# Embedding lookups, pairwise dot-product interactions and a three-layer top MLP

A Trainium2 kernel in raw Bass, and a series of changes to it. Each change is traced through the code, then its result is given.

The sync engine loads ids, table pieces, bottom outputs and weights, while gpsimd gathers rows of the larger tables by indirect DMA into the `X` ring. The ten smallest tables are split by scalar and vector into two `fp32r` parts in `tab`, and tensor looks them up by multiplying with one-hot matrices that vector builds in `onehot`, except that four of them are gathered instead for tiles 0, 1, 8 and 9. Tensor transposes gathered rows into `xt_ps`; scalar moves these, the lookup results and the bottom output into `XT`, from which `gram` forms the dot products of each sample. Vector transposes and folds the products into 351 pairs per sample, and `layer1`, `layer2` and `layer3` compute the MLP in the jobs of `JOBS`, pairs of tiles and then the last two tiles singly. Every handover between engines is ordered by a counting semaphore, and each engine's program order fixes which counts it can post before it waits.

## The inputs

The reference program's inputs, by name, type and shape:

~~~text
r_bottom_output: float32 [2048, 128]
ids: int32 [2048, 26]
tbl_0: float32 [1250, 128]
tbl_1: float32 [12500, 128]
tbl_2: float32 [1250, 128]
tbl_3: float32 [12500, 128]
tbl_4: float32 [125000, 128]
tbl_5: float32 [1250, 128]
tbl_6: float32 [1000, 128]
tbl_7: float32 [1250, 128]
tbl_8: float32 [12500, 128]
tbl_9: float32 [1250, 128]
tbl_10: float32 [12500, 128]
tbl_11: float32 [12500, 128]
tbl_12: float32 [1250, 128]
tbl_13: float32 [12500, 128]
tbl_14: float32 [1000, 128]
tbl_15: float32 [12500, 128]
tbl_16: float32 [12500, 128]
tbl_17: float32 [1000, 128]
tbl_18: float32 [1250, 128]
tbl_19: float32 [1250, 128]
tbl_20: float32 [1000, 128]
tbl_21: float32 [1000, 128]
tbl_22: float32 [1250, 128]
tbl_23: float32 [1250, 128]
tbl_24: float32 [1250, 128]
tbl_25: float32 [1250, 128]
W_top1: float32 [479, 512]
b_top1: float32 [512]
W_top2: float32 [512, 256]
b_top2: float32 [256]
W_top3: float32 [256, 1]
~~~

## The kernel

This version passes the check below.

~~~python
import concourse.bass as bass
import numpy as np
from concourse import mybir
from contextlib import ExitStack
P = 128
BATCH = 2048
TILES = BATCH // P
D = 128
TABLES = 26
SLOTS = TABLES + 1
PAD = 32
NG = SLOTS - 1
HALF = SLOTS // 2
PAIRS = SLOTS * (SLOTS - 1) // 2
N1, N2 = 512, 256
C1 = N1 // P
PARTS = 2
ALWAYS = 16
SOMETIMES = 4
HOT = TABLES - ALWAYS
HOT_BASE = HOT - SOMETIMES
FOUR = 4
BLOCKS = P // PAD
TILE_COLUMNS = BLOCKS * (1 + ALWAYS // FOUR)
BOTTOM_SLOT = ALWAYS + SOMETIMES
ROWS = 128
RING = 7
XTILES = 4
WIDE = 2 * P
STAGES = 5
ONEHOTS = 5
BOTTOMS = 6
PIECE_MAX = 4
RUNS = 2
GROUPS_PER_BANK = 16
CHUNKS = [min(P, PAIRS - P * c) for c in range(-(-PAIRS // P))]
GROUPS = TILES // 2
HOTS = [HOT_BASE, HOT, HOT, HOT, HOT_BASE, HOT, HOT, HOT]
FIRST = [sum(HOTS[:n]) for n in range(GROUPS + 1)]
LOOKUPS = [(n, u) for n in range(GROUPS) for u in range(HOTS[n])]
UNITS = []
for _t in range(TILES):
    if HOTS[_t // 2] == HOT_BASE:
        UNITS.append((_t, None))
    UNITS += [(_t, _j) for _j in range(BLOCKS)]
UNITS_OF = {b: [n for n, (t, j) in enumerate(UNITS) if BLOCKS * t + (j or 0) == b] for b in range(TILES * BLOCKS)}
JOBS = [(2 * m, 2 * m + 1) for m in range(GROUPS - 1)] + [(TILES - 2,), (TILES - 1,)]
JOB_OF = {t: (g, tiles.index(t)) for g, tiles in enumerate(JOBS) for t in tiles}
def hot_slot(u):
    return BOTTOM_SLOT + 1 + u if u < HOT_BASE else ALWAYS + u - HOT_BASE
def pieces(chunks):
    count = -(-chunks // PIECE_MAX)
    return [-(-chunks * h // count) for h in range(count + 1)]
def pick(rows):
    order = sorted(range(TABLES), key=lambda f: (rows[f], f))
    return order[:HOT], sorted(order[HOT:])
def features(hot, gathered):
    return [1 + f for f in gathered + hot[HOT_BASE:]] + [0] + [1 + f for f in hot[:HOT_BASE]]
def pair_row(a, b):
    f, g = min(a, b), max(a, b)
    return f * SLOTS - f * (f + 1) // 2 + g - f - 1
def folded_pairs():
    out = []
    for e in range(HALF, HALF + PAIRS):
        r, c = e // NG, e % NG
        if c >= HALF - r:
            out.append((HALF - r, c + 1))
        else:
            out.append((HALF + r, HALF + 1 + r + c))
    return out
def build(nc, table, rows_in, hot_ids, hot_tables, bottom_t, w1, b1, w2, row_vecs, out):
    fp32, fp32r, i16, i32 = mybir.dt.float32, mybir.dt.float32r, mybir.dt.int16, mybir.dt.int32
    ALU = mybir.AluOpType
    ACT = mybir.ActivationFunctionType
    HC = [t.shape[1] // D for t in hot_tables]
    HC_MAX = max(HC)
    PIECE = [pieces(c) for c in HC]
    FIRST_PIECE = [sum(len(p) - 1 for p in PIECE[:u]) for u in range(HOT + 1)]
    PIECE_OF = [(u, h) for u in range(HOT) for h in range(len(PIECE[u]) - 1)]
    ASKED = [(i, u, h) for i, (n, u) in enumerate(LOOKUPS) for h in range(len(PIECE[u]) - 1)]
    ASKED_AT = {(i, h): p for p, (i, u, h) in enumerate(ASKED)}
    PRODUCTS = [[PARTS * sum(HC[:u]) for u in range(h + 1)] for h in HOTS]
    SLICES = RUNS * BLOCKS * 2
    with ExitStack() as ctx:
        def sb(name, shape, dt=fp32):
            return ctx.enter_context(nc.sbuf_tensor(name, shape, dt))
        def ps(name, shape, dt=fp32):
            return ctx.enter_context(nc.psum_tensor(name, shape, dt))
        def sem(name):
            return ctx.enter_context(nc.semaphore(name))
        ident = sb("ident", [P, P])
        rows_sb = sb("rows_sb", [P, (TILES + 1) * TILE_COLUMNS], i32)
        idx = rows_sb[:, 0:TILES * TILE_COLUMNS]
        X = sb("X", [P, RING, BLOCKS, D])
        XT = sb("XT", [P, XTILES, P, SLOTS])
        ids_wide = sb("ids_wide", [ROWS, HOT, WIDE], i16)
        row_number = sb("row_number", [P, HC_MAX], i16)
        row_value = sb("row_value", [P, HC_MAX])
        stage_sb = sb("stage_sb", [ROWS, STAGES * PIECE_MAX * D])
        stage = [stage_sb[:, PIECE_MAX * D * s:PIECE_MAX * D * (s + 1)] for s in range(STAGES)]
        tab = [sb(f"tab{u}", [ROWS, PARTS, HC[u] * D], fp32r) for u in range(HOT)]
        onehot = [sb(f"onehot{s}", [ROWS, PIECE_MAX, WIDE], fp32r) for s in range(ONEHOTS)]
        bottomT = sb("bottomT", [P, BOTTOMS, P])
        Z = sb("Z", [P, NG, PAD])
        folded = sb("folded", [P, HALF + 1, NG])
        fill_mask = sb("fill_mask", [P, HALF - 1, HALF - 1])
        w1_sb = sb("w1_sb", [P, len(CHUNKS) + 1, N1])
        w2_sb = sb("w2_sb", [P, C1, N2])
        b1_sb = sb("b1_sb", [P, C1])
        vec_sb = sb("vec_sb", [P, 2, N2])
        h1T = stage_sb[:, 0:C1 * 2 * P].rearrange("p (c s) -> p c s", c=C1)
        zt_at = [C1 * 2 * P + len(CHUNKS) * 2 * P * s for s in range(3)]
        ZT = [stage_sb[:, zt_at[s]:zt_at[s + 1]].rearrange("p (c t s) -> p c t s", t=2, s=P) for s in range(2)]
        h2 = sb("h2", [P, N2])
        y = sb("y", [P, TILES])
        xt_ps = ps("xt_ps", [P, 512])
        gram_ps = ps("gram_ps", [P, 2, 512])
        hot_ps = [ps(f"hot_ps{b}", [P, 512]) for b in range(2)]
        zt_ps = ps("zt_ps", [P, 512])
        h2_ps = ps("h2_ps", [P, 512])
        h1_ps = ps("h1_ps", [P, 512])
        rows_loaded = sem("rows_loaded")
        idx_ready = sem("idx_ready")
        gathered = [sem(f"gathered{g}") for g in range(RING)]
        ids_low_in = sem("ids_low_in")
        ids_high_in = sem("ids_high_in")
        stage_in = [sem(f"stage_in{s}") for s in range(STAGES)]
        bottom_in = [sem(f"bottom_in{s}") for s in range(BOTTOMS // 2)]
        w1_in = sem("w1_in")
        w2_in = sem("w2_in")
        b1_in = sem("b1_in")
        vecs_in = sem("vecs_in")
        ident_zero = sem("ident_zero")
        ident_ready = sem("ident_ready")
        mask_ones = sem("mask_ones")
        mask_ready = sem("mask_ready")
        rows_counted = sem("rows_counted")
        row_values = sem("row_values")
        pads_zero = sem("pads_zero")
        part0 = sem("part0")
        part1 = sem("part1")
        onehot_ready = sem("onehot_ready")
        piece_used = sem("piece_used")
        hot_full = sem("hot_full")
        hot_placed = sem("hot_placed")
        bottom_placed = sem("bottom_placed")
        xt_full = sem("xt_full")
        xt_moved = sem("xt_moved")
        gram_full = sem("gram_full")
        z_ready = sem("z_ready")
        folded_high = sem("folded_high")
        folded_all = sem("folded_all")
        zt_full = sem("zt_full")
        zt_moved = sem("zt_moved")
        h1_full = sem("h1_full")
        h1_moved = sem("h1_moved")
        h2_full = sem("h2_full")
        h2_moved = sem("h2_moved")
        prod_done = sem("prod_done")
        y_out = sem("y_out")
        block = ctx.enter_context(nc.Block())
        def wait(eng, s, value):
            if value > 0:
                eng.wait_ge(s, value)
        def h1_bank(g, c):
            if g < len(JOBS) - 1:
                return h1_ps[:, 2 * P * (c % 2):2 * P * (c % 2) + P * len(JOBS[g])]
            return (h1_ps, xt_ps, hot_ps[0], hot_ps[1])[c][:, 0:P]
        def slice_of(b, begin=0, end=RUNS):
            n = b // (2 * BLOCKS) + 1
            if n == GROUPS:
                return n, 0, 0
            at = RUNS * (b % (2 * BLOCKS))
            return n, PRODUCTS[n][-1] * (at + begin) // SLICES, PRODUCTS[n][-1] * (at + end) // SLICES
        def ended(b):
            n, low, high = slice_of(b)
            return [FIRST[n] + u for u in range(HOTS[n % GROUPS]) if low < PRODUCTS[n % GROUPS][u + 1] <= high]
        def pieces_ended(b):
            n, low, high = slice_of(b)
            return [ASKED_AT[FIRST[n] + u, h] for u in range(HOTS[n % GROUPS]) for h in range(len(PIECE[u]) - 1)
                    if low < PRODUCTS[n % GROUPS][u] + PARTS * PIECE[u][h + 1] <= high]
        def is_last(p):
            i, u, h = ASKED[p]
            return h == len(PIECE[u]) - 2
        def wait_bottom(eng, t):
            eng.wait_ge(bottom_in[t // 2 % 3], 16 * (t // BOTTOMS + 1))
        @block.sync
        def _(sp):
            LOW = HOT // 2
            def load_low_ids(n):
                if n > 0:
                    sp.wait_ge(onehot_ready, ASKED_AT[FIRST[n - 1] + LOW, 0])
                sp.dma_start(ids_wide[:, 0:LOW, :], hot_ids[n:n + 1, 0:LOW, :].to_broadcast([ROWS, LOW, WIDE])
                             ).then_inc(ids_low_in, 16)
            def load_high_ids(n):
                wait(sp, onehot_ready, ASKED_AT[FIRST[n], 0])
                sp.dma_start(ids_wide[:, LOW:HOTS[n], :],
                             hot_ids[n:n + 1, LOW:HOTS[n], :].to_broadcast([ROWS, HOTS[n] - LOW, WIDE])
                             ).then_inc(ids_high_in, 16)
            def load_piece(q):
                u, h = PIECE_OF[q]
                begin, end = PIECE[u][h], PIECE[u][h + 1]
                wait(sp, part1, q - STAGES + 1)
                sp.dma_start(stage[q % STAGES][:, 0:D * (end - begin)], hot_tables[u][:, D * begin:D * end]
                             ).then_inc(stage_in[q % STAGES], 16)
            def load_bottom(k):
                slot = k % (BOTTOMS // 2)
                if k >= BOTTOMS // 2:
                    sp.wait_ge(h1_full, C1 * (k - BOTTOMS // 2 + 1))
                    sp.wait_ge(bottom_placed, 2 * (k - BOTTOMS // 2 + 1))
                sp.dma_start(bottomT[:, 2 * slot:2 * slot + 2, :], bottom_t[:, 2 * k:2 * k + 2, :]
                             ).then_inc(bottom_in[slot], 16)
            sp.dma_start(rows_sb[:], rows_in).then_inc(rows_loaded, 16)
            load_piece(0)
            load_low_ids(0)
            for q in range(1, STAGES):
                load_piece(q)
            load_high_ids(0)
            for q in range(STAGES, FIRST_PIECE[HOT_BASE]):
                load_piece(q)
            sp.dma_start(b1_sb[:], b1).then_inc(b1_in, 16)
            load_bottom(0)
            load_low_ids(1)
            for q in range(FIRST_PIECE[HOT_BASE], FIRST_PIECE[HOT_BASE + 1]):
                load_piece(q)
            load_high_ids(1)
            for q in range(FIRST_PIECE[HOT_BASE + 1], FIRST_PIECE[HOT]):
                load_piece(q)
            load_bottom(1)
            load_bottom(2)
            sp.dma_start(w1_sb[:], w1).then_inc(w1_in, 16)
            sp.dma_start(w2_sb[:], w2).then_inc(w2_in, 16)
            sp.dma_start(vec_sb[:], row_vecs.to_broadcast([P, 2, N2])).then_inc(vecs_in, 16)
            for n in range(2, GROUPS):
                load_low_ids(n)
                load_high_ids(n)
                if n >= BOTTOMS // 2:
                    load_bottom(n)
            sp.wait_ge(prod_done, TILES)
            sp.dma_start(out, y[:]).then_inc(y_out, 16)
            sp.wait_ge(y_out, 16)
        @block.gpsimd
        def _(pool):
            pool.memset(ident[:], 0.0).then_inc(ident_zero, 1)
            pool.wait_ge(ident_zero, 1)
            pool.affine_select(out=ident[:], in_=ident[:], compare_op=ALU.not_equal, fill=1.0, base=0,
                               pattern=[[-1, P]], channel_multiplier=1).then_inc(ident_ready, 1)
            pool.iota(row_number[:], pattern=[[ROWS, HC_MAX]], base=0, channel_multiplier=1
                      ).then_inc(rows_counted, 1)
            pool.memset(fill_mask[:], 1.0).then_inc(mask_ones, 1)
            pool.wait_ge(mask_ones, 1)
            pool.affine_select(out=fill_mask[:], in_=fill_mask[:], compare_op=ALU.is_ge, fill=0.0,
                               base=HALF - 2, pattern=[[-1, HALF - 1], [-1, HALF - 1]], channel_multiplier=0
                               ).then_inc(mask_ready, 1)
            pool.wait_ge(idx_ready, 1)
            for n, (t, j) in enumerate(UNITS):
                wait(pool, xt_full, n - RING + 1)
                for k in range(FOUR):
                    column = TILE_COLUMNS * t + (k if j is None else BLOCKS + FOUR * j + k)
                    pool.indirect_dma_start(X[:, n % RING, k, :], None, table,
                                            bass.IndirectOffsetOnAxis(idx[:, column:column + 1], 0)
                                            ).then_inc(gathered[n % RING], 16)
        @block.tensor
        def _(pe):
            def transposes(n):
                pe.wait_ge(gathered[n % RING], 16 * FOUR * (n // RING + 1))
                wait(pe, xt_moved, n)
                for k in range(FOUR):
                    mm = pe.transpose(xt_ps[:, P * k:P * (k + 1)], X[:, n % RING, k, :], ident[:])
                mm.then_inc(xt_full, 1)
            def gram(b, run):
                t, j = b // BLOCKS, b % BLOCKS
                if run == 0:
                    pe.wait_ge(xt_moved, UNITS_OF[b][-1] + 1)
                    if j == 0:
                        pe.wait_ge(hot_placed, FIRST[t // 2 + 1])
                        pe.wait_ge(bottom_placed, t + 1)
                        wait(pe, z_ready, t)
                count = PAD // RUNS
                for pos in range(PAD * j + count * run, PAD * j + count * (run + 1)):
                    group, q = pos // 4, pos % 4
                    at = NG * (group % GROUPS_PER_BANK)
                    sample = XT[:, t % XTILES, pos, :]
                    mm = pe.matmul(gram_ps[PAD * q:PAD * q + SLOTS, group // GROUPS_PER_BANK, at:at + NG],
                                   sample, sample[:, 1:SLOTS], start=True, stop=True)
                if run == RUNS - 1:
                    mm.then_inc(gram_full, 1)
            def lookups(n, begin, end):
                for at in range(begin, end):
                    u = sum(1 for p in PRODUCTS[n][1:] if p <= at)
                    i = FIRST[n] + u
                    c, part = (at - PRODUCTS[n][u]) // PARTS, (at - PRODUCTS[n][u]) % PARTS
                    if at == PRODUCTS[n][u]:
                        wait(pe, hot_placed, i - 1)
                    h = sum(1 for begin in PIECE[u][1:] if begin <= c)
                    p = ASKED_AT[i, h]
                    if part == 0 and c == PIECE[u][h]:
                        if n < 2:
                            pe.wait_ge(part0, FIRST_PIECE[u] + h + 1)
                            pe.wait_ge(part1, FIRST_PIECE[u] + h + 1)
                        pe.wait_ge(onehot_ready, p + 1)
                    mm = pe.matmul(hot_ps[i % 2][:, 0:WIDE], tab[u][:, part, D * c:D * (c + 1)],
                                   onehot[p % ONEHOTS][:, c - PIECE[u][h], :],
                                   start=(c == 0 and part == 0), stop=(c == HC[u] - 1 and part == PARTS - 1))
                    if at + 1 == PRODUCTS[n][u + 1]:
                        mm.then_inc(hot_full, 1)
                    elif part == PARTS - 1 and c + 1 == PIECE[u][h + 1]:
                        mm.then_inc(piece_used, 1)
            def lookup_run(b, run):
                n, low, high = slice_of(b, run, run + 1)
                lookups(n, low, high)
            def z_transposes(t):
                pe.wait_ge(folded_all, t + 1)
                wait(pe, zt_moved, t)
                pairs = folded[:].rearrange("p r c -> p (r c)")[:, HALF:HALF + PAIRS]
                for c, k in enumerate(CHUNKS):
                    mm = pe.transpose(zt_ps[0:k, P * c:P * (c + 1)], pairs[:, P * c:P * c + k], ident[:])
                mm.then_inc(zt_full, 1)
            def layer1(g, c):
                tiles = JOBS[g]
                count = len(tiles)
                if c == 0:
                    if g == 0:
                        pe.wait_ge(w1_in, 16)
                    pe.wait_ge(zt_moved, tiles[-1] + 1)
                    wait_bottom(pe, tiles[0])
                if g == len(JOBS) - 1:
                    pe.wait_ge(h1_moved, C1 * g)
                    pe.wait_ge(xt_moved, len(UNITS))
                    pe.wait_ge(hot_placed, len(LOOKUPS))
                elif c % 2 == 0:
                    wait(pe, h1_moved, C1 * g + c)
                bottom = tiles[0] % BOTTOMS
                pe.matmul(h1_bank(g, c), w1_sb[:, len(CHUNKS), P * c:P * (c + 1)],
                          bottomT[:, bottom:bottom + count, :], start=True, stop=False)
                for j, k in enumerate(CHUNKS):
                    mm = pe.matmul(h1_bank(g, c), w1_sb[0:k, j, P * c:P * (c + 1)],
                                   ZT[g % 2][0:k, j, 0:count, :], start=False, stop=(j == len(CHUNKS) - 1))
                mm.then_inc(h1_full, 1)
            def layer2(t):
                g = JOB_OF[t][0]
                if t == 0:
                    pe.wait_ge(w2_in, 16)
                wait(pe, h2_moved, t)
                for c in range(C1):
                    pe.wait_ge(h1_moved, C1 * g + c + 1)
                    mm = pe.matmul(h2_ps[:, 0:N2], h1T[:, c, P * (t % 2):P * (t % 2 + 1)], w2_sb[:, c, :],
                                   start=(c == 0), stop=(c == C1 - 1))
                mm.then_inc(h2_full, 1)
            def mlp(t, j):
                g = t // 2 - 1
                if j == 1 and t > 0:
                    z_transposes(t - 1)
                if t == TILES - 1 and j >= 2:
                    layer1(len(JOBS) - 2, 2 * (j - 2))
                    layer1(len(JOBS) - 2, 2 * (j - 2) + 1)
                if g >= 0:
                    if t % 2 == 0 and j >= 2:
                        layer1(g, j - 2)
                    if t % 2 == 1 and j < 2:
                        layer1(g, j + 2)
                    if t % 2 == 1 and j >= 2:
                        layer2(2 * g + j - 2)
            def step(b):
                for n in UNITS_OF.get(b + 1, [])[:-1]:
                    transposes(n)
                lookup_run(b, 0)
                for n in UNITS_OF.get(b + 1, [])[-1:]:
                    transposes(n)
                gram(b, 0)
                for run in range(1, RUNS):
                    lookup_run(b, run)
                    gram(b, run)
                mlp(b // BLOCKS, b % BLOCKS)
            pe.wait_ge(ident_ready, 1)
            pe.wait_ge(pads_zero, 2)
            for u in range(HOT_BASE):
                lookups(0, PRODUCTS[0][u], PRODUCTS[0][u + 1])
                if u >= 3 and u - 3 in UNITS_OF[0]:
                    transposes(u - 3)
            for b in range(TILES * BLOCKS):
                step(b)
            z_transposes(TILES - 1)
            layer2(TILES - 2)
            for c in range(C1):
                layer1(len(JOBS) - 1, c)
            layer2(TILES - 1)
        def move_xt(eng, copy, n):
            t, j = UNITS[n]
            eng.wait_ge(xt_full, n + 1)
            if j is None:
                wait(eng, gram_full, BLOCKS * (t - XTILES + 1))
                copy(XT[:, t % XTILES, :, ALWAYS:ALWAYS + SOMETIMES],
                     xt_ps[:].rearrange("d (s f) -> d s f", f=FOUR)).then_inc(xt_moved, 1)
            else:
                wait(eng, gram_full, BLOCKS * (t - XTILES) + j + 1)
                copy(XT[:, t % XTILES, PAD * j:PAD * (j + 1), 0:ALWAYS].rearrange("d s (k f) -> d s k f", f=FOUR),
                     xt_ps[:].rearrange("d (k s f) -> d s k f", s=PAD, f=FOUR)).then_inc(xt_moved, 1)
        @block.vector
        def _(dve):
            def one_hot(p):
                if p >= len(ASKED):
                    return
                i, u, h = ASKED[p]
                n = LOOKUPS[i][0]
                if u == 0 and h == 0:
                    dve.wait_ge(ids_low_in, 16 * (n + 1))
                if u == HOT // 2 and h == 0:
                    dve.wait_ge(ids_high_in, 16 * (n + 1))
                before = p - ONEHOTS
                if before >= 0 and is_last(before):
                    dve.wait_ge(hot_full, ASKED[before][0] + 1)
                elif before >= 0:
                    dve.wait_ge(piece_used, sum(1 for k in range(before + 1) if not is_last(k)))
                for c in range(PIECE[u][h], PIECE[u][h + 1]):
                    compared = dve.tensor_scalar(onehot[p % ONEHOTS][:, c - PIECE[u][h], :], ids_wide[:, u, :],
                                                 row_value[:, c:c + 1], None, ALU.is_equal)
                compared.then_inc(onehot_ready, 1)
            def z_transpose(t):
                dve.wait_ge(gram_full, BLOCKS * (t + 1))
                wait(dve, folded_all, t)
                dve.transpose(Z[:].rearrange("p g (b m) -> p g b m", b=2),
                              gram_ps[:, :, 0:NG * GROUPS_PER_BANK].rearrange("p b (m g) -> p g b m", g=NG)
                              ).then_inc(z_ready, 1)
            def fold(t):
                dve.wait_ge(z_ready, t + 1)
                wait(dve, zt_full, t)
                dve.tensor_copy(folded[:], Z[:, :, HALF::-1].rearrange("p g f -> p f g")).then_inc(folded_high, 1)
                dve.wait_ge(folded_high, t + 1)
                first = PAD * (HALF - 1) + HALF + 1 + PAD + 1
                low = Z[:].rearrange("p g f -> p (g f)")[:, first:first + (PAD + 1) * (HALF - 1)]
                dve.copy_predicated(folded[:, 1:HALF, 0:HALF - 1], fill_mask[:].bitcast(i32),
                                    low.rearrange("p (r c) -> p r c", c=PAD + 1)[:, :, 0:HALF - 1]
                                    ).then_inc(folded_all, 1)
            def move_zt(t):
                g, at = JOB_OF[t]
                dve.wait_ge(zt_full, t + 1)
                wait(dve, h1_full, C1 * (g - 1))
                dve.tensor_copy(ZT[g % 2][:, :, at, :],
                                zt_ps[:, 0:len(CHUNKS) * P].rearrange("p (c s) -> p c s", s=P)).then_inc(zt_moved, 1)
            def layer3(t):
                if t == 0:
                    dve.wait_ge(vecs_in, 16)
                dve.wait_ge(h2_full, t + 1)
                wait(dve, prod_done, t)
                dve.tensor_tensor(h2[:], h2_ps[:, 0:N2], vec_sb[:, 0, :], ALU.add).then_inc(h2_moved, 1)
                dve.wait_ge(h2_moved, t + 1)
                dve.scalar_tensor_tensor(h2[:], h2[:], 0.0, vec_sb[:, 1, :], ALU.max, ALU.mult,
                                         accum_out=y[:, t:t + 1]).then_inc(prod_done, 1)
            def split_second(q):
                u, h = PIECE_OF[q]
                at = slice(D * PIECE[u][h], D * PIECE[u][h + 1])
                dve.wait_ge(part0, q + 1)
                dve.tensor_tensor(tab[u][:, 1, at], stage[q % STAGES][:, 0:at.stop - at.start], tab[u][:, 0, at],
                                  ALU.subtract).then_inc(part1, 1)
            def step(b):
                t, j = b // BLOCKS, b % BLOCKS
                if j == 0 and t > 0:
                    z_transpose(t - 1)
                if j == 2 and t > 0:
                    move_zt(t - 1)
                for p in pieces_ended(b):
                    one_hot(p + ONEHOTS)
                if j == 0 and t > 0:
                    fold(t - 1)
                if b < SOMETIMES:
                    u = HOT_BASE + b
                    for q in range(FIRST_PIECE[u], FIRST_PIECE[u + 1]):
                        split_second(q)
                if t >= 3 and t % 2 == 1 and j == 3:
                    layer3(t - 3)
                if t >= 4 and t % 2 == 0 and j == 0:
                    layer3(t - 3)
            dve.wait_ge(rows_loaded, 16)
            chunks = idx.rearrange("p (t c) -> p t c", t=TILES)
            starts = rows_sb[:, TILES * TILE_COLUMNS:].rearrange("p (t c) -> p t c", t=1)
            dve.tensor_tensor(chunks, chunks, starts.to_broadcast([P, TILES, TILE_COLUMNS]), ALU.add
                              ).then_inc(idx_ready, 1)
            dve.memset(gram_ps[:], 0.0).then_inc(pads_zero, 1)
            dve.memset(zt_ps[:], 0.0).then_inc(pads_zero, 1)
            dve.wait_ge(rows_counted, 1)
            dve.tensor_copy(row_value[:], row_number[:]).then_inc(row_values, 1)
            dve.wait_ge(row_values, 1)
            for q in range(FIRST_PIECE[HOT_BASE]):
                split_second(q)
                one_hot(q)
            dve.wait_ge(mask_ready, 1)
            for p in range(FIRST_PIECE[HOT_BASE], FIRST_PIECE[HOT_BASE] + ONEHOTS):
                one_hot(p)
            for b in range(TILES * BLOCKS):
                step(b)
            z_transpose(TILES - 1)
            fold(TILES - 1)
            layer3(TILES - 3)
            move_zt(TILES - 1)
            layer3(TILES - 2)
            layer3(TILES - 1)
        @block.scalar
        def _(act):
            def moves(b):
                for n in UNITS_OF.get(b, []):
                    move_xt(act, nc.scalar.copy, n)
            def place_hot(i):
                n, u = LOOKUPS[i]
                at = 2 * n % XTILES
                act.wait_ge(hot_full, i + 1)
                wait(act, gram_full, 2 * BLOCKS * (n - 1))
                act.copy(XT[:, at:at + 2, :, hot_slot(u)], hot_ps[i % 2][:, 0:WIDE].rearrange("d (t s) -> d t s", t=2)
                         ).then_inc(hot_placed, 1)
            def place_bottom(t):
                if t == TILES:
                    return
                wait(act, gram_full, BLOCKS * (t - XTILES + 1))
                wait_bottom(act, t)
                act.copy(XT[:, t % XTILES, :, BOTTOM_SLOT].rearrange("d (g q) -> d g q", q=4),
                         bottomT[:, t % BOTTOMS, :].rearrange("d (q g) -> d g q", q=4)).then_inc(bottom_placed, 1)
            def relu(g, c):
                tiles = JOBS[g]
                act.wait_ge(h1_full, C1 * g + (c + 1 if g == len(JOBS) - 1 else c - c % 2 + 2))
                if c == 0:
                    wait(act, h2_full, tiles[0] if len(tiles) == 2 else tiles[0] - 1)
                if g == 0 and c == 0:
                    act.wait_ge(part1, FIRST_PIECE[HOT])
                at = P * (tiles[0] % 2)
                act.activation(h1T[:, c, at:at + P * len(tiles)], h1_bank(g, c), ACT.Relu,
                               bias=b1_sb[:, c:c + 1]).then_inc(h1_moved, 1)
            def split_first(q):
                u, h = PIECE_OF[q]
                at = slice(D * PIECE[u][h], D * PIECE[u][h + 1])
                act.wait_ge(stage_in[q % STAGES], 16 * (q // STAGES + 1))
                act.copy(tab[u][:, 0, at], stage[q % STAGES][:, 0:at.stop - at.start]).then_inc(part0, 1)
            def relus(t, j):
                g = t // 2 - 1
                if g >= 0 and t % 2 == 1 and j == 0:
                    relu(g, 0)
                    relu(g, 1)
                if g >= 0 and t % 2 == 1 and j == 2:
                    relu(g, 2)
                    relu(g, 3)
            def step(b):
                t, j = b // BLOCKS, b % BLOCKS
                relus(t, j)
                moves(b + 1)
                for i in ended(b):
                    place_hot(i)
                if j == 2:
                    place_bottom(t + 1)
                if b < SOMETIMES:
                    u = HOT_BASE + b
                    for q in range(FIRST_PIECE[u], FIRST_PIECE[u + 1]):
                        split_first(q)
                if t == TILES - 1 and j >= 2:
                    relu(len(JOBS) - 2, 2 * (j - 2))
                    relu(len(JOBS) - 2, 2 * (j - 2) + 1)
            for u in range(HOT_BASE):
                for q in range(FIRST_PIECE[u], FIRST_PIECE[u + 1]):
                    split_first(q)
                if u > 0:
                    place_hot(u - 1)
                if u >= 4 and u - 4 in UNITS_OF[0]:
                    move_xt(act, nc.scalar.copy, u - 4)
            place_hot(HOT_BASE - 1)
            act.wait_ge(b1_in, 16)
            place_bottom(0)
            for b in range(TILES * BLOCKS):
                step(b)
            for c in range(C1):
                relu(len(JOBS) - 1, c)
def kernel(**inputs):
    import numpy as _np
    import concourse.bacc as _bacc
    from concourse import mybir as _mybir
    from concourse.bass_utils import run_bass_kernel_spmd as _run
    tables = [_np.asarray(inputs[f"tbl_{f}"]) for f in range(TABLES)]
    hot, rest = pick([t.shape[0] for t in tables])
    ids = _np.asarray(inputs["ids"])
    pos = _np.arange(P)
    lane = PAD * (pos % 4) + pos // 4
    sample = lane[None, :] * TILES + _np.arange(TILES)[:, None]
    listed = rest + hot[HOT_BASE:]
    starts = _np.cumsum([0] + [tables[f].shape[0] for f in listed])[:-1].astype(_np.int32)
    wanted = ids[sample][:, :, listed].reshape(TILES, BLOCKS, PAD, TILE_COLUMNS // BLOCKS, FOUR)
    always = wanted[:, :, :, :-1].transpose(2, 4, 0, 1, 3).reshape(P, TILES, ALWAYS)
    extra = wanted[:, :, :, -1].transpose(2, 3, 0, 1).reshape(P, TILES, BLOCKS)
    columns = _np.concatenate([extra, always], axis=2).reshape(P, TILES * TILE_COLUMNS)
    lists = starts.reshape(TILE_COLUMNS // BLOCKS, FOUR).T
    lists = _np.concatenate([_np.repeat(lists[:, -1:], BLOCKS, axis=1), _np.tile(lists[:, :-1], (1, BLOCKS))], axis=1)
    starts = _np.tile(lists, (PAD, 1))
    hot_ids = ids[sample][:, :, hot].reshape(GROUPS, WIDE, HOT).transpose(0, 2, 1).astype(_np.int16)
    feature = features(hot, rest)
    pairs = [pair_row(feature[a], feature[b]) for a, b in folded_pairs()]
    order = pairs + [0] * (P * len(CHUNKS) - PAIRS) + [PAIRS + d for d in range(D)]
    w1 = _np.asarray(inputs["W_top1"])[order].reshape(len(CHUNKS) + 1, P, N1).transpose(1, 0, 2)
    host = {
        "table": _np.concatenate([tables[f] for f in listed], axis=0),
        "rows": _np.concatenate([columns, starts], axis=1),
        "hot_ids": hot_ids,
        "bottom_t": _np.asarray(inputs["r_bottom_output"]).reshape(P, TILES, D).transpose(2, 1, 0),
        "w1": w1,
        "b1": _np.asarray(inputs["b_top1"]).reshape(C1, P).T,
        "w2": _np.asarray(inputs["W_top2"]).reshape(C1, P, N2).transpose(1, 0, 2),
        "vecs": _np.stack([_np.asarray(inputs["b_top2"]), _np.asarray(inputs["W_top3"])[:, 0]])[None],
    }
    for u, f in enumerate(hot):
        padded = _np.pad(tables[f], ((0, -tables[f].shape[0] % ROWS), (0, 0)))
        host[f"hot{u}"] = padded.reshape(-1, ROWS, D).transpose(1, 0, 2).reshape(ROWS, -1)
    nc = _bacc.Bacc("TRN2", target_bir_lowering=False, num_devices=1, dynamic_dma_scratch_size=4096)
    arrays, dram = {}, {}
    for name, a in host.items():
        a = _np.ascontiguousarray(a)
        arrays[f"in_{name}_dram"] = a
        dram[name] = nc.dram_tensor(f"in_{name}_dram", a.shape, _mybir.dt.from_np(a.dtype), kind="ExternalInput").ap()
    out = nc.dram_tensor("out_0_dram", (P, TILES), _mybir.dt.float32, kind="ExternalOutput").ap()
    build(nc, dram["table"], dram["rows"], dram["hot_ids"], [dram[f"hot{u}"] for u in range(HOT)],
          dram["bottom_t"], dram["w1"], dram["b1"], dram["w2"], dram["vecs"], out)
    r = _run(nc, [arrays], core_ids=[0])
    return _np.asarray(r.results[0]["out_0_dram"]).reshape(BATCH, 1)
~~~

## The check

Each version is built for the chip and then run in the instruction-level simulator with its race detector on. The run must end, and the outputs must be finite and agree with the reference within bounds. A version can fail by a data race (a PSUM bank conflict among them), a semaphore race, a deadlock, NaN or inf, wrong values, a read of memory that it has not written, or a refusal by the build. The simulator fills memory that was never written with NaN and refuses most reads of bytes that still belong to an earlier tile.

## Change 1, to the kernel above

~~~diff
--- before.py
+++ after.py
@@ -281,8 +281,8 @@
                     group, q = pos // 4, pos % 4
                     at = NG * (group % GROUPS_PER_BANK)
                     sample = XT[:, t % XTILES, pos, :]
-                    mm = pe.matmul(gram_ps[PAD * q:PAD * q + SLOTS, group // GROUPS_PER_BANK, at:at + NG],
-                                   sample, sample[:, 1:SLOTS], start=True, stop=True)
+                    mm = pe.matmul(gram_ps[PAD * q:PAD * q + NG, group // GROUPS_PER_BANK, at:at + NG],
+                                   sample[:, 0:NG], sample[:, 1:SLOTS], start=True, stop=True)
                 if run == RUNS - 1:
                     mm.then_inc(gram_full, 1)
             def lookups(n, begin, end):
@@ -376,8 +376,9 @@
             pe.wait_ge(pads_zero, 2)
             for u in range(HOT_BASE):
                 lookups(0, PRODUCTS[0][u], PRODUCTS[0][u + 1])
-                if u >= 3 and u - 3 in UNITS_OF[0]:
-                    transposes(u - 3)
+                if u == 3:
+                    for n in UNITS_OF[0]:
+                        transposes(n)
             for b in range(TILES * BLOCKS):
                 step(b)
             z_transposes(TILES - 1)
@@ -557,8 +558,7 @@
                     split_first(q)
                 if u > 0:
                     place_hot(u - 1)
-                if u >= 4 and u - 4 in UNITS_OF[0]:
-                    move_xt(act, nc.scalar.copy, u - 4)
+            moves(0)
             place_hot(HOT_BASE - 1)
             act.wait_ge(b1_in, 16)
             place_bottom(0)
~~~

The change narrows the stationary operand and output of `gram` to `NG` rows, groups the `UNITS_OF[0]` transposes after lookup 3, and puts `moves(0)` after the scalar preamble's loop. Two things are to be checked: whether every `gram_ps` row that `fold` selects through `Z` and `fill_mask` is written by `gram`, and whether scalar reaches `moves(0)` without lookups that tensor issues after `transposes(1)`.

`gram` now writes rows 0 to 25 of each 32-partition group, and `z_transpose` turns row f into `Z[:, g, f]`. In `fold`, `first` is 431 = 13·32 + 15, so row r, column c of `folded` takes `Z[:, 12 + r, 14 + r + c]`. `fill_mask` keeps (r − 1) + c ≤ 11, so r + c = 12 selects f = 26. That row holds only the zeros of `dve.memset(gram_ps[:], 0.0)`: twelve pairs with slot 26 would be zero. `fold(0)` needs four `gram_full` counts, so this fault lies behind the preamble.

In the preamble, tensor issues `transposes(0)` and `transposes(1)` directly after lookup 3, when `hot_full` can reach 4. `transposes(1)` carries `wait(pe, xt_moved, n)`, a wait for 1. Scalar posts that in `moves(0)`, after its loop. Pass u = 5 of the loop contains `place_hot(4)`, which waits `act.wait_ge(hot_full, i + 1)`, that is 5. The fifth count is posted by lookup 4, which tensor issues after `transposes(1)`. Tensor needs `moves(0)`, `moves(0)` needs lookup 4, and lookup 4 is behind tensor's wait: a deadlock.

Verdict: it deadlocks.

Result: the version deadlocked.

~~~text
DeadlockException: Deadlock detected!
simulate(): machine quiescent with 29 timeline(s) still parked — deadlock:
  core 0 I-1143: parked on DeviceAcquire { device: Engine { engine: PE, component: WAIT_STAGE }, role: OTHER, parts: DeviceParts { mask: 65535, mode: 0 } }
  core 0 I-1143: parked on SemWait { wait: SyncWait { sync_type: semaphore, id: 138, ant_name: Some("xt_moved"), wait_mode: sem_ge_imm, wait_value: Some(1), wait_reg: None }, receive_overhead_ns: 29 }
  core 0 I-1144: parked on DeviceAcquire { device: Engine { engine: PE, component: WAIT_STAGE }, role: OTHER, parts: DeviceParts { mask: 65535, mode: 0 } }
  core 0 I-1145: parked on DeviceAcquire { device: Engine { engine: PE, component: WAIT_STAGE }, role: OTHER, parts: DeviceParts { mask: 65535, mode: 0 } }
[cut]
~~~

## Change 2, to the kernel above

~~~diff
--- before.py
+++ after.py
@@ -24,7 +24,10 @@
 TILE_COLUMNS = BLOCKS * (1 + ALWAYS // FOUR)
 BOTTOM_SLOT = ALWAYS + SOMETIMES
 ROWS = 128
-RING = 7
+RING = 4
+TURNED = 2
+AHEAD = 3
+EARLY = 4
 XTILES = 4
 WIDE = 2 * P
 STAGES = 5
@@ -32,10 +35,13 @@
 BOTTOMS = 6
 PIECE_MAX = 4
 RUNS = 2
+SPLIT_STEPS = 4
 GROUPS_PER_BANK = 16
 CHUNKS = [min(P, PAIRS - P * c) for c in range(-(-PAIRS // P))]
 GROUPS = TILES // 2
-HOTS = [HOT_BASE, HOT, HOT, HOT, HOT_BASE, HOT, HOT, HOT]
+LAST = 2 * BLOCKS * (GROUPS - 1)
+HOTS = [HOT_BASE] + [HOT] * (GROUPS - 1)
+LATE = HOTS.index(HOT)
 FIRST = [sum(HOTS[:n]) for n in range(GROUPS + 1)]
 LOOKUPS = [(n, u) for n in range(GROUPS) for u in range(HOTS[n])]
 UNITS = []
~~~

The change sets `RING` to 4, makes every group after the first in `HOTS` take `HOT` lookups, and adds several constants. Two things are to be checked: whether each `X` slot is refilled only after `transposes` has read it, with `gathered` counts that match, and whether `place_hot` fills all `SOMETIMES` columns of `XT` for tiles 8 and 9 before `gram` reads them.

Gpsimd fills slot n % 4 after `wait(pool, xt_full, n - RING + 1)`, that is n − 3. `transposes(n - 4)` posts count n − 3 on its fourth transpose, and the Trainium skill's TensorE page states that matmuls complete in program order, so all four reads of the slot are over. A fill adds 4·16 = 64 to its semaphore, and unit n waits for 64·(n // 4 + 1). The next fill of a slot starts only after that wait passed, so counts of two fills never mix. After `idx_ready`, the only wait in front of each gather is for a transpose four units earlier.

`HOTS[4]` is 10, so tiles 8 and 9 have no `(t, None)` unit, and `hot_slot(u)` gives columns 16 to 19 for u = 6 to 9. `place_hot` writes `XT[:, at:at + 2, :, hot_slot(u)]` with at = 0, both tiles at once, after `gram_full` 24, which covers tiles 4 and 5, the slots' former holders. `slice_of(31)` ends at 16/16 of the products, so over blocks 24 to 31 `ended` names all ten lookups, 36 to 45. `gram(32, 0)` and `gram(36, 0)` wait for `hot_placed` at `FIRST[5]` = 46, so every column is written before it is read.

Verdict: it passes the check.

Result: the version passed the check.

## Change 3, to the kernel above

~~~diff
--- before.py
+++ after.py
@@ -351,9 +351,6 @@
                 g = t // 2 - 1
                 if j == 1 and t > 0:
                     z_transposes(t - 1)
-                if t == TILES - 1 and j >= 2:
-                    layer1(len(JOBS) - 2, 2 * (j - 2))
-                    layer1(len(JOBS) - 2, 2 * (j - 2) + 1)
                 if g >= 0:
                     if t % 2 == 0 and j >= 2:
                         layer1(g, j - 2)
@@ -362,16 +359,38 @@
                     if t % 2 == 1 and j >= 2:
                         layer2(2 * g + j - 2)
             def step(b):
-                for n in UNITS_OF.get(b + 1, [])[:-1]:
-                    transposes(n)
                 lookup_run(b, 0)
-                for n in UNITS_OF.get(b + 1, [])[-1:]:
-                    transposes(n)
                 gram(b, 0)
                 for run in range(1, RUNS):
                     lookup_run(b, run)
                     gram(b, run)
                 mlp(b // BLOCKS, b % BLOCKS)
+            def last_step(b):
+                j = b % BLOCKS
+                if b < TILES * BLOCKS - BLOCKS:
+                    gram_block(b)
+                    mlp(b // BLOCKS, j)
+                if b == TILES * BLOCKS - BLOCKS:
+                    gram_block(b)
+                    layer1(len(JOBS) - 3, 2)
+                    layer1(len(JOBS) - 3, 3)
+                if b == TILES * BLOCKS - BLOCKS + 1:
+                    gram_block(b)
+                    z_transposes(TILES - 2)
+                    layer2(TILES - 4)
+                if b == TILES * BLOCKS - BLOCKS + 2:
+                    gram_block(b)
+                    layer1(len(JOBS) - 2, 0)
+                    layer1(len(JOBS) - 2, 1)
+                    layer1(len(JOBS) - 2, 2)
+                    layer1(len(JOBS) - 2, 3)
+                    layer2(TILES - 3)
+                if b == TILES * BLOCKS - 1:
+                    layer2(TILES - 2)
+                    gram_block(b)
+            def gram_block(b):
+                for run in range(RUNS):
+                    gram(b, run)
             pe.wait_ge(ident_ready, 1)
             pe.wait_ge(pads_zero, 2)
             for u in range(HOT_BASE):
~~~

The change removes the `transposes` calls from the tensor engine's `step` and the final-tile `layer1` calls from `mlp`, and defines `last_step` and `gram_block`. Two things are to be checked: whether every unit in `UNITS` is still transposed so that `xt_full` reaches each awaited count, and whether `layer1(len(JOBS) - 2, c)` is still issued for every `c` so that `h1_full` reaches the counts `relu` awaits.

The `transposes` call that remains is the preamble's, for units 0 and 1, so `xt_full` ends at 2. Tensor's loop still calls `step(b)` for every block; `last_step` and `gram_block` are only defined. Scalar's preamble moves units 0 and 1, and its `step(0)` then runs `moves(b + 1)`, where `move_xt` for unit 2 waits `eng.wait_ge(xt_full, n + 1)`, that is 3. Nothing tensor still executes posts that count.

Behind this wait in scalar's order stand `place_hot(6)` and the `split_first` calls for table 6. Tensor's lookup 8, third of group 1, begins with `wait(pe, hot_placed, i - 1)`, a wait for 7, and the preamble placed only 6; `gram(1, 0)` needs `xt_moved` 3 from the stuck move. Vector's `split_second` for table 6 waits for `part0`. All three engines stop.

For `layer1`, `mlp` now covers jobs 0 to 6, so `h1_full` reaches 28. `relu(7, 0)` waits for 30, and `layer2(14)`, ahead of job 8's `layer1`, waits for `h1_moved` 29. That is a second deadlock, but it lies in tile 15, far behind `step(0)`.

Verdict: it deadlocks.

Result: the version deadlocked.

~~~text
DeadlockException: Deadlock detected!
simulate(): machine quiescent with 29 timeline(s) still parked — deadlock:
  core 0 I-1283: parked on SemWait { wait: SyncWait { sync_type: semaphore, id: 135, ant_name: Some("hot_placed"), wait_mode: sem_ge_imm, wait_value: Some(7), wait_reg: None }, receive_overhead_ns: 12 }
  core 0 I-277: parked on SemWait { wait: SyncWait { sync_type: semaphore, id: 137, ant_name: Some("xt_full"), wait_mode: sem_ge_imm, wait_value: Some(3), wait_reg: None }, receive_overhead_ns: 8 }
  core 0 I-5344: parked on SemWait { wait: SyncWait { sync_type: semaphore, id: 130, ant_name: Some("part0"), wait_mode: sem_ge_imm, wait_value: Some(14), wait_reg: None }, receive_overhead_ns: 7 }
[cut]
~~~

## Change 4, to the kernel above

~~~diff
--- before.py
+++ after.py
@@ -557,8 +557,7 @@
                     split_first(q)
                 if u > 0:
                     place_hot(u - 1)
-                if u >= 4 and u - 4 in UNITS_OF[0]:
-                    move_xt(act, nc.scalar.copy, u - 4)
+            moves(0)
             place_hot(HOT_BASE - 1)
             act.wait_ge(b1_in, 16)
             place_bottom(0)
~~~

The change takes the `move_xt` calls out of the scalar preamble's loop and runs `moves(0)` after it, before `place_hot(HOT_BASE - 1)`. Two things are to be checked: whether scalar reaches `moves(0)` using only lookups that tensor issues before `transposes(1)` waits on `xt_moved`, and whether each unit of `UNITS_OF[0]` is moved exactly once and in order before `gram(0, 0)` reads `XT`.

Tensor issues lookups 0 to 3, `transposes(0)`, lookup 4, then `transposes(1)` with its wait for `xt_moved` 1. Scalar's loop ends with `place_hot(4)`, which needs `hot_full` 5, the count of lookup 4, already ahead of that wait. Its last `split_first`, q = `FIRST_PIECE[6]` − 1, needs a load gated by `part1` at q − 4. Thus `split_second(q - 5)` must finish, behind `one_hot(q - 6)`, whose slot is freed by piece q − 11. That piece belongs to lookup 4 or earlier unless table 5 has 12 or more pieces. Twelve need at least 45 chunks; `pick` sorts by rows, so `tab` 5 to 9 would take at least 5·45 = 225 KiB, above the 224 KiB partition of the Trainium skill's SBUF page. Scalar therefore reaches `moves(0)`.

`moves(0)` runs `move_xt` for units 0 and 1 in order. Unit 0 waits for `xt_full` 1, posted after lookup 3; its `xt_moved` releases `transposes(1)`, which posts 2 for unit 1. Scalar's `step(0)` runs `moves(1)`, so neither unit is moved twice. `gram(0, 0)` waits for `xt_moved` 2, `hot_placed` 6 and `bottom_placed` 1 before reading `XT`.

Verdict: it passes the check.

Result: the version passed the check.
